# A change to a kernel

A Trainium2 kernel in raw Bass. Each change is traced through the code before it is run; then its result is given, and at the end why.

## The inputs

From the reference program:

~~~python
kernel_name = 'mk_macaron_d1_jaxref_r4_7463c1'
~~~

The reference program's inputs, by name, type and shape:

~~~text
L0_attn_x: float32 [4, 1024, 256]
L0_attn_Wq: float32 [256, 256]
L0_attn_bq: float32 [256]
L0_attn_Wk: float32 [256, 256]
L0_attn_bk: float32 [256]
L0_attn_Wv: float32 [256, 256]
L0_attn_bv: float32 [256]
L0_attn_Wo: float32 [256, 256]
L0_attn_bo: float32 [256]
L0_attn_J_attn: float32 [16, 16, 16]
L0_attn_lambda_attn: float32 []
L0_ffn_Wg: float32 [256, 8]
L0_ffn_W_in: float32 [8, 256, 1024]
L0_ffn_W_out: float32 [8, 512, 256]
~~~

## The kernel

This version passes the check below. Parts that the changes do not touch are left out, as marked.

~~~python
from contextlib import ExitStack
import concourse.bass as bass
from concourse import mybir
F32 = mybir.dt.float32
F32R = mybir.dt.float32r
BF16 = mybir.dt.bfloat16
I32 = mybir.dt.int32
ALU = mybir.AluOpType
ACT = mybir.ActivationFunctionType
AX = mybir.AxisListType
P = 128
BATCH, SEQ, D = 4, 1024, 256
TOK = BATCH * SEQ
NT = TOK // P
KD = D // P
# ... lines 16 to 29 left out
class Kit:
# ... lines 31 to 56 left out
    def sem(self, name):
        return self.ctx.enter_context(self.nc.semaphore(name))
# ... lines 59 to 95 left out
HEADS, HD = 16, 16
GH = 4
NG = HEADS // GH
HP = 32
HV = HD + 1
PACK = 6 * HD
KT = SEQ // P
QC = 512
# ... lines 104 to 120 left out
        a, to = z * APART, z // KD * EXP
# ... lines 122 to 154 left out
def expert_weights(kit, ctx, r):
# ... lines 156 to 160 left out
    held["hi"].append(sb("w_hi1", F32R))
    held["lo"].append(sb("w_lo1", F32R))
# ... lines 163 to 181 left out
def of_heads(o_dram):
    return o_dram.rearrange("g (j r) (a c) -> (g j) r a c", j=GH, a=2)
# ... lines 184 to 189 left out
def load_attended(eng, o, o_dram, i, k, sem):
    b, half = divmod(i, SEQ // QC)
    heads = slice(b * HEADS + k * HEADS_K, b * HEADS + (k + 1) * HEADS_K)
    eng.dma_start(o[:, k, :], of_heads(o_dram)[heads, 0:HD, half, :]).then_inc(sem, 16)
def load_inverses(eng, inv, inv_dram, i, k, sem):
    b, half = divmod(i, SEQ // QC)
    heads = slice(b * HEADS + k * HEADS_K, b * HEADS + (k + 1) * HEADS_K)
# ... lines 197 to 204 left out
def route(kit, c, r, x_dram, wg_dram, w_in_dram, w_out_dram, xn_dram, sum_dram, held, tail=None):
    nc, x, wg = kit.nc, c["x"], c["wg"]
    CH, G = 2, NT // 4
    U = NT // CH
    PIECES = 4
    N = NK // PIECES
    PARTS = [slice(0, U), slice(U, NT)] if r == 0 else [slice(0, U), slice(U, U + U // 2), slice(U + U // 2, NT)]
    H = G // 2
    with ExitStack() as ctx:
# ... lines 214 to 264 left out
        held.update(list_ready=list_ready, w_split=w_split, sums_out=sums_out)
# ... lines 266 to 323 left out
        def vector(dve):
            link = chain(kit, dve, "dve_step")
            def variances(part):
                tiles = PARTS[part]
                variance_of(nc, link, c["stats"][:, tiles, :], [a[:, tiles] for a in tmp], root_ready)
            def deviations(part):
                tiles = PARTS[part]
                rstd_of(nc, link, c["stats"][:, tiles, :], rstd[:, tiles], shift[:, tiles], [a[:, tiles] for a in tmp],
# ... lines 332 to 384 left out
            else:
                nc.vector.memset(lgT_ps[:], 0.0).then_inc(blank, 1)
                for part, tiles in enumerate(PARTS):
                    for t in range(NT)[tiles]:
# ... lines 389 to 391 left out
                    dve.wait_ge(stats_done, tiles.stop)
# ... lines 393 to 395 left out
                    for g in BY_DVE:
                        if tiles.start <= g * 4 < tiles.stop:
# ... lines 398 to 401 left out
            def choose(i):
                tiles = slice(i * U, (i + 1) * U)
                dve.wait_ge(logits_done, (i + 1) * H // CH)
                for k, scores in enumerate((lg[i], left[:])):
                    link(nc.vector.reduce_max(top[:, k, tiles], scores, AX.X))
                    link(nc.vector.tensor_tensor(pick[:], scores, wide(top[:, k, tiles]), ALU.is_ge))
                    link(nc.vector.tensor_tensor(pick[:], pick[:], rank, ALU.mult))
                    link(nc.vector.reduce_max(rk[:, k, tiles], pick[:], AX.X))
                    nc.vector.tensor_tensor(hot_bf[:, k, tiles, :], rank, wide(rk[:, k, tiles]), ALU.is_equal).then_inc(hot_ready, 1)
                    if k == 0:
                        dve.wait_ge(hot_ready, i * TOPK + 1)
                        link(nc.vector.scalar_tensor_tensor(left[:], hot_bf[:, 0, tiles, :], MASKED, lg[i], ALU.mult, ALU.add))
            def centre(i):
                tiles = slice(i * U, (i + 1) * U)
                nc.vector.tensor_tensor(prob[i][:], lg[i], wide(top[:, 0, tiles]), ALU.subtract).then_inc(centred, 1)
                nc.vector.tensor_tensor(behind[i][:], top[:, 1, tiles], top[:, 0, tiles], ALU.subtract).then_inc(centred, 1)
            def weigh(i):
                tiles = slice(i * U, (i + 1) * U)
                dve.wait_ge(powered, (i + 1) * 2)
                link(nc.vector.reduce_sum(den[:], prob[i][:], AX.X))
                link(nc.vector.reciprocal(best[:, 0, tiles], den[:]))
                nc.vector.tensor_tensor(best[:, 1, tiles], behind[i][:], best[:, 0, tiles], ALU.mult).then_inc(weighed, 1)
# ... lines 424 to 463 left out
            def late_columns(z):
                kts = slice(z * N, (z + 1) * N)
# ... lines 466 to 479 left out
            tokens(slice(0, ST), first_ps[:, 0:ST], first_ps[:, ST:])
# ... lines 481 to 483 left out
            tokens(slice(ST, SLOTS), late_ps[:, 0:LATE], late_ps[:, LATE:])
        def scalar(act):
            if r == 0:
                nc.scalar.dma_start(c["wg"][:], wg_dram.rearrange("(k p) e -> p k e", p=P)).then_inc(c["wg_in"], 16)
            def roots(part):
                tiles = PARTS[part]
                act.wait_ge(root_ready, part + 1)
                nc.scalar.activation(rstd[:, tiles], tmp[2][:, tiles], ACT.Sqrt, scale=1.0 / D).then_inc(root_done, 1)
# ... lines 492 to 671 left out
def experts(kit, c, r, w_in_dram, w_out_dram, xn_dram, sum_dram, held):
    nc = kit.nc
    with ExitStack() as ctx:
# ... lines 675 to 830 left out
        def scalar(act):
# ... lines 832 to 837 left out
            def body(i, u, more, first=False):
# ... lines 839 to 850 left out
                def results(ci, some=slice(None)):
# ... lines 852 to 882 left out
                else:
                    results(1, slice(0, -1))
                    gelu(2)
                    results(1, slice(-1, None))
# ... lines 887 to 889 left out
        def tensor(pe):
# ... lines 891 to 901 left out
            def body(i, u, more, first=False):
# ... lines 903 to 923 left out
                def down(ci, some=slice(None)):
# ... lines 925 to 952 left out
                else:
                    down(1, slice(0, -1))
                    up(2)
                    down(1, slice(-1, None))
# ... lines 957 to 962 left out
FIRST_LATER = SEQ // QC
ALL_HALVES = BATCH * SEQ // QC
def projections(kit, ctx, w):
# ... lines 966 to 972 left out
    proj = {"w": w, **weights, "means": means,
            "bias": sb("bias", [P, 3, KD]), "shift": sb("shift", [P, NT]), "rstd": sb("rstd", [P, NT]),
            "vals": sb("vals", [P, NG, U_HALF, GH, HV]),
# ... lines 976 to 983 left out
Q_HI, T_HI, Q_LO, T_LO, K_HI, TK_HI, K_LO, TK_LO = range(8)
HALF, OUTS = GH * HD, 2 * 16
# ... lines 986 to 988 left out
def send_pack(eng, packs, pack, i, g, arrays, out, sides=(0, 1)):
    b, half = divmod(i, SEQ // QC)
    for z in sides:
        eng.dma_start(packs[b * NG + 2 * g + z, :, :, half * QC:(half + 1) * QC].rearrange("a p c -> p a c")[:, arrays, :],
                      pack[z * HALF:(z + 1) * HALF, arrays, :].bitcast(F32)).then_inc(out, 16)
def send_values(eng, v_dram, vals, i, out, groups=range(NG)):
    b, half = divmod(i, SEQ // QC)
    for g in groups:
        eng.dma_start(v_dram[b * NG + g, :, half * U_HALF:(half + 1) * U_HALF, :].rearrange("p t c -> p (t c)"),
# ... lines 998 to 1005 left out
def load_biases(eng, proj):
    w, loaded = proj["w"], proj["rest_in"]
    for m, name in enumerate(("bq", "bk")):
        for k in range(KD):
            eng.dma_start(proj["bias"][:, m, k:k + 1], w[name][k * P:(k + 1) * P].rearrange("(p o) -> p o", o=1)).then_inc(loaded, 16)
    eng.dma_start(proj["bv"][:], w["bv"].partition_broadcast(P)).then_inc(loaded, 16)
    eng.dma_start(proj["lam"][:], w["lam"].partition_broadcast(P)).then_inc(loaded, 16)
def load_group(eng, group, packs, v_dram, gi, sem):
    load_queries_and_keys(eng, group, packs, gi, sem)
    load_values(eng, group, v_dram, gi, sem)
def load_queries_and_keys(eng, group, packs, gi, sem):
    qp, kp, _ = group
    rows = packs.rearrange("n a (r j) c -> n (a r) (j c)", j=GH)[bass.ds(gi, 1), :, :]
    for t, to, at, n in ((qp, 0, 0, 4 * HD), (qp, 4 * HD, 0, 2 * HD), (kp, 0, 4 * HD, 2 * HD), (kp, 2 * HD, 4 * HD, 4 * HD)):
        eng.dma_start(t[to:to + n, :, :].rearrange("p j c -> p (j c)").bitcast(F32),
                      rows[:, at:at + n, :].rearrange("o p c -> (o p) c")).then_inc(sem, 16)
def load_values(eng, group, v_dram, gi, sem):
    eng.dma_start(group[2][:].rearrange("p t h c -> p (t h c)"), v_dram[gi, :, :, :].rearrange("p t c -> p (t c)")).then_inc(sem, 16)
GROUP_LOADS = 5
def group_tiles(kit, ctx, u):
    return (kit.sb(f"a_qp{u}", [PACK + 1, GH, SEQ], F32R, ctx), kit.sb(f"a_kp{u}", [PACK + 1, GH, SEQ], F32R, ctx),
            kit.sb(f"a_vg{u}", [P, KT, GH, HV], F32, ctx))
# ... lines 1028 to 1030 left out
def load_heads_directly(eng, tile, pack, half, arrays, rows, sem):
    for a in arrays:
        for to in rows[a]:
            eng.dma_start(tile[to:to + HD, :, half * QC:(half + 1) * QC].bitcast(F32), pack[0:HALF, a, :].bitcast(F32)).then_inc(sem, 16)
Q_ROWS = {Q_HI: (0, 4 * HD), T_HI: (HD, 5 * HD), Q_LO: (2 * HD,), T_LO: (3 * HD,)}
K_ROWS = {K_HI: (0, 2 * HD), TK_HI: (HD, 3 * HD), K_LO: (4 * HD,), TK_LO: (5 * HD,)}
DIRECT_LOADS = sum(len(to) for rows in (Q_ROWS, K_ROWS) for to in rows.values())
def project(kit, c, passing, proj, sum_dram, packs, v_dram, group, group_in):
    nc, x = kit.nc, c["x"]
    U = QC // P
    BT = NT // BATCH
    STAGES = [(i, g) for g in range(KD) for i in range(FIRST_LATER)]
    n_stages = len(STAGES)
    NY = 3
    with ExitStack() as ctx:
# ... lines 1046 to 1048 left out
        pack = [sb(f"pack{u}", [P, 8, QC], F32R)[:] for u in range(FIRST_LATER)]
        raw = sb("w_raw", [P, PROJ_W + KD * P])
        pack += [sb(f"pack{u}", [P, 8, QC], F32R)[:] for u in range(FIRST_LATER, n_stages)]
        vals = [proj["vals"], sb("vals1", [P, NG, U, GH, HV])]
# ... lines 1053 to 1062 left out
        (stats_done, v_ready, root_ready, root_done, deviated, normed, tposed, x_hi_done, x_lo_done, w_high, w_low,
         y_done, high_q, high_k, high_t, low_q, low_k, low_pool, low_tq, low_t, t_done, v_done, v_read, side_out, late_out) = kit.sems_until(
            passing, "q", "stats_done v_ready root_ready root_done deviated normed tposed x_hi_done x_lo_done w_high w_low "
            "y_done high_q high_k high_t low_q low_k low_pool low_tq low_t t_done v_done v_read side_out late_out")
        v_out = kit.sems_until(passing, "q_v_out", "0 1")
        landed = proj["heads_in"]
        proj["computed"] = [(high_t, n_stages), (low_t, n_stages), (low_pool, 2 + n_stages), (v_ready, 3 + FIRST_LATER * U), (deviated, 3)]
        proj["read"] = [(high_t, n_stages), (high_k, 3 * n_stages), (low_k, n_stages), (low_t, n_stages), (v_read, FIRST_LATER * U)]
        proj["outs"] = [(side_out, FIRST_LATER * 2 * 16), (late_out, FIRST_LATER * 4 * 16), (v_out[1], NG * 16), (v_out[0], NG * 16)]
        PIECES = [(0, U), (U, BT)] + [(BT, 2 * BT), (2 * BT, NT)]
        W_AT = [(m * KD * D, (m + 1) * KD * D) for m in range(3)] + [(PROJ_W, PROJ_W + KD * P)]
        def sync(sp):
# ... lines 1075 to 1081 left out
            reload(1)
            load_weights_of(sp, proj, raw, 1)
            load_weights_of(sp, proj, raw, 3)
            load_biases(sp, proj)
            load_weights_of(sp, proj, raw, 2)
            for z in range(2, len(PIECES)):
                reload(z)
            for n, (i, g) in enumerate(STAGES):
                if n == n_stages - 1:
                    continue
                if n == 2:
                    for half in range(FIRST_LATER):
                        sp.wait_ge(v_ready, 3 + (half + 1) * U)
                        send_values(sp, v_dram, vals[half], half, v_out[half])
                if g == 0:
                    sp.wait_ge(low_q, n + 1)
                    load_heads_directly(sp, group[0], pack[n], i, (Q_HI, Q_LO), Q_ROWS, landed)
                    sp.wait_ge(low_k, n + 1)
                    load_heads_directly(sp, group[1], pack[n], i, (K_HI, K_LO), K_ROWS, landed)
                    sp.wait_ge(low_pool, 2 + n + 1)
                    load_heads_directly(sp, group[1], pack[n], i, (TK_HI, TK_LO), K_ROWS, landed)
                    sp.wait_ge(low_t, n + 1)
                    load_heads_directly(sp, group[0], pack[n], i, (T_HI, T_LO), Q_ROWS, landed)
                    if n == FIRST_LATER - 1:
# ... lines 1106 to 1117 stand in the diff
            pool.wait_ge(v_ready, 2)
            nc.gpsimd.memset(group[1][PACK:PACK + 1, :, :].bitcast(F32), 1.0).then_inc(v_ready, 1)
            pool.wait_ge(v_ready, 3)
            for z, m in ((3, 3), (4, 2)):
                pool.wait_ge(w_high, z)
                a, b = W_AT[m]
                nc.gpsimd.tensor_tensor(w_lo[:, a:b], raw[:, a:b], w_hi[:, a:b].bitcast(F32), ALU.subtract).then_inc(low_pool, 1)
            for n in range(n_stages):
                if n >= FIRST_LATER:
                    pool.wait_ge(high_q, 3 * n + 3)
                    nc.gpsimd.tensor_tensor(tq_lo[n % 2][:], tq[n % 2][:], tq_hi[n % 2][:].bitcast(F32), ALU.subtract).then_inc(low_tq, 1)
                pool.wait_ge(high_k, 3 * n + 3)
                nc.gpsimd.tensor_tensor(pack[n][:, TK_LO, :], tk[n % 2][:], pack[n][:, TK_HI, :].bitcast(F32),
                                        ALU.subtract).then_inc(low_pool, 1)
            for i in range(FIRST_LATER):
                for u in range(U):
                    pool.wait_ge(v_read, i * U + u + 1)
                    some = vals[i][:, :, u, :, 0:HD]
                    nc.gpsimd.tensor_tensor(some, some, bv[:].rearrange("p (g h c) -> p g h c", h=GH, c=HD), ALU.add).then_inc(v_ready, 1)
        def statistics(dve, z):
            dve.wait_ge(proj["x_in"][z], 16)
            for t in range(*PIECES[z]):
                tile_stats(nc, c, t).then_inc(stats_done, 1)
        def variances(dve, link, t0, t1):
            ts = slice(t0, t1)
            dve.wait_ge(stats_done, t1)
            variance_of(nc, link, c["stats"][:, ts, :], [a[:, ts] for a in tmp], root_ready)
        def deviations(dve, link, t0, t1, done):
            ts = slice(t0, t1)
            rstd_of(nc, link, c["stats"][:, ts, :], rstd[:, ts], shift[:, ts], [a[:, ts] for a in tmp], root_done, done).then_inc(deviated, 1)
            dve.wait_ge(deviated, done)
        def roots(act, t0, t1, done):
            act.wait_ge(root_ready, done)
            ts = slice(t0, t1)
            nc.scalar.activation(rstd[:, ts], tmp[2][:, ts], ACT.Sqrt, scale=1.0 / D).then_inc(root_done, 1)
        def vector(dve):
# ... lines 1154 to 1172 left out
            def queries_low(n):
                i, g = STAGES[n]
# ... lines 1175 to 1177 left out
                nc.vector.scalar_tensor_tensor(pack[n][:, Q_LO, :], y_ps[2 * n % NY][:], bias[:, 2, g:g + 1], pack[n][:, Q_HI, :].bitcast(F32),
                                               ALU.add, ALU.subtract).then_inc(low_q, 1)
            def keys_low(n):
                i, g = STAGES[n]
                dve.wait_ge(high_k, 3 * n + 3)
                nc.vector.scalar_tensor_tensor(pack[n][:, K_LO, :], y_ps[(2 * n + 1) % NY][:], bias[:, 1, g:g + 1], pack[n][:, K_HI, :].bitcast(F32),
                                               ALU.add, ALU.subtract).then_inc(low_k, 1)
            def tangents_low(n):
                dve.wait_ge(high_t, n + 1)
                nc.vector.scalar_tensor_tensor(pack[n][:, T_LO, :], t_ps[:], lam[:, 0:1], pack[n][:, T_HI, :].bitcast(F32),
                                               ALU.mult, ALU.subtract).then_inc(low_t, 1)
# ... lines 1189 to 1219 left out
        def scalar(act):
# ... lines 1221 to 1237 left out
            def queries_high(n):
                i, g = STAGES[n]
                y = y_ps[2 * n % NY][:]
                act.wait_ge(y_done, 2 * n + 1)
                nc.scalar.activation(pack[n][:, Q_HI, :], y, ACT.Identity, bias=bias[:, 2, g:g + 1]).then_inc(high_q, 1)
# ... lines 1243 to 1248 left out
            def keys_high(n):
                i, g = STAGES[n]
                y = y_ps[(2 * n + 1) % NY][:]
                act.wait_ge(y_done, 2 * n + 2)
                nc.scalar.activation(pack[n][:, K_HI, :], y, ACT.Identity, bias=bias[:, 1, g:g + 1]).then_inc(high_k, 1)
                if n > 1:
                    act.wait_ge(low_pool, 2 + n - 1)
                nc.scalar.activation(tk[n % 2][:], y, ACT.Tanh, bias=bias[:, 1, g:g + 1]).then_inc(high_k, 1)
                nc.scalar.activation(pack[n][:, TK_HI, :], y, ACT.Tanh, bias=bias[:, 1, g:g + 1]).then_inc(high_k, 1)
            def tangents_high(n):
                act.wait_ge(t_done, n + 1)
                nc.scalar.activation(pack[n][:, T_HI, :], t_ps[:], ACT.Copy, scale=lam[:, 0:1]).then_inc(high_t, 1)
            def values_raw(i):
                for u in range(U):
                    act.wait_ge(v_done, i * U + u + 1)
                    nc.scalar.copy(vals[i][:, :, u, :, 0:HD], v_ps[u % 2][:, 0:D].rearrange("p (g h c) -> p g h c", h=GH, c=HD)).then_inc(v_read, 1)
# ... lines 1265 to 1287 left out
        def tensor(pe):
# ... lines 1289 to 1302 left out
            def queries(n):
                i, g = STAGES[n]
# ... lines 1305 to 1307 left out
                if n > 1:
                    pe.wait_ge(low_k, n - 1)
                split_product(y_ps[2 * n % NY][:], [(wt(a, 0, k, g * P, P), b[i][:, k, :]) for k in range(KD)
                                                    for a, b in ((w_hi, x_hi), (w_hi, x_lo), (w_lo, x_hi))], y_done)
            def keys(n):
                i, g = STAGES[n]
# ... lines 1314 to 1319 left out
            def tangents(n):
                i, g = STAGES[n]
                if n == 0:
                    pe.wait_ge(low_pool, 1)
                else:
                    pe.wait_ge(high_t, n)
                    pe.wait_ge(low_t, n)
# ... lines 1327 to 1329 left out
            def values(i, u):
                if (i, u) == (0, 0):
                    pe.wait_ge(low_pool, 2)
# ... lines 1333 to 1335 left out
                                                    for a, b in ((x_hi, w_hi), (x_lo, w_hi), (x_hi, w_lo))], v_done)
            run(no_values_yet, 16)
            pe.wait_ge(stats_done, U)
            run(no_values_yet, 2)
            pe.wait_ge(root_ready, 1)
            run(no_values_yet, 4)
            transposes(0)
            run(no_values_yet, 5)
            pe.wait_ge(x_hi_done, 1)
            run(no_values_yet, 4)
            queries(0)
            keys(0)
            transposes(1)
            tangents(0)
            queries(1)
            keys(1)
            queries(2)
            tangents(1)
            keys(2)
            queries(3)
            tangents(2)
            keys(3)
            tangents(3)
            for u in range(U):
# ... lines 1360 to 1369 stand in the diff
EARLY = (BATCH - 1) * HEADS * 2
def last_tiles(kit, ctx):
    late = lambda n: [kit.sb(f"p_{n}{z}", [P, KD, QC], F32, ctx) for z in range(2)]
    return {"wo": kit.sb("p_wo", [P, KD, D], F32, ctx), "mean": late("mean"), "inv": late("inv"),
            "mean_third": late("mean_third"), "inv_third": late("inv_third"), "pad": kit.sb("p_pad", [P, 2 * P // 8], F32, ctx)}
def attend(kit, c, proj, sum_dram, packs, v_dram, o_dram, inv_dram, wo_dram, bo_dram, group, group_in):
    nc, x = kit.nc, c["x"]
    GROUPS = BATCH * NG
    NB = 3
    def diagonal(k0):
        return [(k0, 0, 0, QC, 0), (k0 + 3, 7 * P, 3 * P, P, P), (k0 + 1, 4 * P, P, 3 * P, 0)], [(k0 + 2, 0, 2 * P, 2 * P, 0)]
    A0, B0 = diagonal(0)
    A1, B1 = diagonal(4)
    full_pair = lambda k0: [(k0, 0, 0, QC, 0), (k0 + 1, QC, 0, QC, 0)]
    STEPS = [(0, A0), (0, B0), (1, full_pair(0)), (1, full_pair(2)), (1, A1), (1, B1)]
    WIDTH = [1024, 256, 1024, 1024, 1024, 256]
    NS = len(STEPS)
    UNITS = [(0, 0, 1), (3, 0, 4), (1, 0, 2), (4, 0, 3), (2, 0, 3), (5, 0, 4), (4, 3, 2), (6, 0, 4), (5, 4, 2), (7, 0, 4), (6, 4, 3), (7, 4, 4)]
    NU = len(UNITS)
    with ExitStack() as ctx:
        sb = lambda n, s, dt=F32: kit.sb(f"a_{n}", s, dt, ctx)
        ps = lambda n, s: kit.ps(f"a_{n}", s, ctx)
        with ExitStack() as over:
            second = group_tiles(kit, over, 1)
        tail = last_tiles(kit, ctx)
        tiles = [group, second, group_tiles(kit, ctx, 2)]
        qp, kp, vg = zip(*tiles)
        wts = [sb(f"wts{u}", [P, GH, 2 * QC]) for u in range(2)]
        parts = [sb(f"parts{u}", [P, GH, KT, 2]) for u in range(2)]
        tops = [sb(f"tops{u}", [P, GH * KT]) for u in range(2)]
        neg = [c["stats"][:].rearrange("p t s -> p (t s)")[0:GH * KT, 0:P].bitcast(F32R), sb("neg1", [GH * KT, P], F32R)[:]]
# ... lines 1401 to 1409 left out
        pack = room[:, 0:8, :].bitcast(F32R)
        full = [room[:, 8 + z, :] for z in range(4)]
        xh = room[:, 12:14, :].rearrange("p a c -> p (a c)")
        s_ps = [ps(f"s{u}", [P, 2 * QC]) for u in range(2)]
        NM = 3
        m_ps = [ps(f"m{u}", [P, QC])[:] for u in range(NM)] + [s_ps[0][:, QC:], s_ps[1][:, 0:QC], s_ps[1][:, QC:]]
        o_ps = ps("o", [P, QC])
        (made, bo_in, scored, weighed, cleared, mixed, maxed, max_read, topped, turned, negated, o_taken,
         bo_added, sums_in, inverted, inv_out) = kit.sems(
            "a", "made bo_in scored weighed cleared mixed maxed max_read topped turned negated o_taken bo_added sums_in inverted inv_out")
        (normed, tposed, x_hi_done, x_rest, y_done, full_done, xh_in, high, low, t_done, t_full, v_done, v_read, v_out, q_out, k_out, blank) = kit.sems(
            "b", "normed tposed x_hi_done x_rest y_done full_done xh_in high low t_done t_full v_done v_read v_out q_out k_out blank")
        x_back = kit.sems("b_x_back", "0 1 2 3")
        wo_in, averaged, out_done, out_read, stats_done = kit.sems("c", "wo_in averaged out_done out_read stats_done")
        mean_in, tail_in = kit.sems("c_mean_in", "0 1 2 3") * 2, kit.sems("c_tail_in", "0 1")
        loaded = [group_in] + kit.sems("a_loaded", "1 2")
        heads_in = proj["heads_in"]
        row_in = kit.sem("a_row_in")
        stored = kit.sems("a_stored", "0 1")
        NL = GROUP_LOADS
        MIX0, OUT0 = 2, 16
        on_diagonal = lambda s: [b for b in STEPS[s][1] if b[0] // 4 == STEPS[s][0]]
        clears = [sum(len(on_diagonal(z)) for z in range(s)) for s in range(NS + 1)]
        SHARE = [2] * (NS * GH)
        Q, PER_GROUP, LEAD, LAG = NS * GH, GH * NU, NU, 4
        assert len(SHARE) == Q and sum(SHARE) == PER_GROUP
        EVENTS, after_units = [], [0]
# ... lines 1437 to 1443 stand in the diff
            first = PER_GROUP * (g + 1) + LEAD + sum(SHARE[:q])
            at = lambda units: after_units[min(units, len(after_units) - 1)]
            return EVENTS[at(first):at(first + SHARE[q])]
        LATER = range(FIRST_LATER, ALL_HALVES)
        HOSTS = 2 * (len(LATER) - 1)
        INVERT_AT = [10, 12, 14, 16]
        assert len(INVERT_AT) * P == QC
        BO_FROM, BO_TILES = HOSTS + 1, NT // (GROUPS - HOSTS - 2) // 2
        IN_FIRST = {6: (("x", 0), ("x", 1)), 8: (("y", 0, 0),), 10: (("y", 0, 1),), 14: (("v", 0),), 17: (("v", 1),), 21: (("t", 0),),
                    24: (("v", 2),), 27: (("v", 3),), 31: (("y", 1, 0),), 34: (("y", 1, 1),), 54: (("t", 1),)}
        IN_GROUP = ({0: ("x", 0), 3: ("x", 1), 5: ("y", 0, 0), 6: ("y", 0, 1), 13: ("t", 0), 18: ("v", 0), 21: ("v", 1), 23: ("v", 2)},
                    {5: ("y", 1, 0), 6: ("y", 1, 1), 9: ("v", 3), 15: ("t", 1)},
                    {0: ("x", 0), 3: ("x", 1), 7: ("y", 0, 0), 9: ("y", 0, 1), 14: ("t", 0), 18: ("v", 0), 21: ("v", 1), 23: ("v", 2)})
        def half_in(g):
            return FIRST_LATER + 1 + g // 2
        def project_at(g, q):
            if g == GROUPS - 1:
                return [("o", q)] if q < IN_ATTENTION else []
            what = IN_GROUP[2 if g == 0 else g % 2].get(q) if 0 <= g < HOSTS else None
            return [what[:1] + (half_in(g),) + what[1:]] if what else []
        def first_events():
            some = []
            for at, event in enumerate(EVENTS[:after_units[PER_GROUP + LEAD]]):
                some += [what[:1] + (FIRST_LATER,) + what[1:] for what in IN_FIRST.get(at, ())]
                some.append(event)
            return some
        ORDER = first_events()
        for g in range(GROUPS):
# ... lines 1472 to 1486 left out
        def groups(body):
            for g in range(GROUPS):
                body(g, g % NB)
        def sync(sp):
            def next_groups(g, u):
                sp.wait_ge(mixed, MIX0 + (g + 1) * NS)
                load_group(nc.sync, tiles[u], packs, v_dram, g + NB, loaded[u])
            for ch in range(2):
                sp.sem_inc(stored[ch], OUT0)
            def packs_out(i, g):
                sp.wait_ge(low, nth(i, g) * 5 + 4)
                send_pack(sp, packs, pack, i, g, slice(K_HI, 8), k_out)
                sp.wait_ge(low, nth(i, g) * 5 + 5)
                send_pack(sp, packs, pack, i, g, slice(0, K_HI), q_out)
            def values_out(i):
                sp.wait_ge(v_read, (i + 1 - FIRST_LATER) * U_HALF)
                send_values(sp, v_dram, vals, i, v_out)
            def next_half(i):
                sp.wait_ge(tposed, nth(i))
                load_half(sp, xh, sum_dram, i, xh_in)
            def all_out(i):
                sp.wait_ge(q_out, nth(i + 1) * OUTS)
                sp.wait_ge(k_out, nth(i + 1) * OUTS)
                sp.wait_ge(v_out, (i + 1 - FIRST_LATER) * NG * 16)
            for done, n in proj["computed"]:
                sp.wait_ge(done, n)
            sp.wait_ge(heads_in, FIRST_LATER * DIRECT_LOADS * 16)
            sp.wait_ge(proj["side_out"], FIRST_LATER * 2 * 16)
            load_queries_and_keys(sp, tiles[1], packs, 1, loaded[1])
# ... lines 1516 to 1524 stand in the diff
                sp.wait_ge(out, n)
            load_group(nc.sync, tiles[2], packs, v_dram, 2, loaded[2])
            packs_out(FIRST_LATER, 1)
            for g in range(HOSTS):
                i = half_in(g)
                if g % 2 == 0:
                    packs_out(i, 0)
                    if i + 1 in LATER:
                        next_half(i + 1)
                else:
                    values_out(i)
                    packs_out(i, 1)
                    all_out(i)
                next_groups(g, g % NB)
            sp.dma_start(bo[:], bo_dram.partition_broadcast(P)).then_inc(bo_in, 16)
            for q in range(4):
                rows = slice(q * TOK // 4, (q + 1) * TOK // 4)
                sp.dma_start(x[:, q * NT // 4 * D:(q + 1) * NT // 4 * D].rearrange("p (t d) -> p t d", d=D),
                             sum_dram[rows, :].rearrange("(t p) d -> p t d", p=P)).then_inc(x_back[q], 16)
            def all_stored(n):
                for ch in range(2):
                    sp.wait_ge(stored[ch], OUT0 + n * 16)
            def load_heads(i):
# ... lines 1548 to 1552 left out
            for g in range(HOSTS, GROUPS - NG - 1):
                next_groups(g, g % NB)
            for i in range(2):
                load_heads(i)
            all_stored(GROUPS - NG)
            sp.dma_start(sums, of_heads(o_dram)[0:EARLY // 2, HD, :, :]).then_inc(sums_in, 16)
            next_groups(GROUPS - NG - 1, (GROUPS - NG - 1) % NB)
# ... lines 1560 to 1566 left out
            next_groups(GROUPS - NG, (GROUPS - NG) % NB)
# ... lines 1568 to 1570 left out
            sp.wait_ge(mixed, MIX0 + (GROUPS - 2) * NS)
# ... lines 1572 to 1575 left out
            all_stored(GROUPS - 2)
# ... lines 1577 to 1588 left out
            all_stored(GROUPS)
        def gpsimd(pool):
# ... lines 1591 to 1597 left out
            pool.wait_ge(proj["side_out"], FIRST_LATER * 2 * 16)
# ... lines 1599 to 1608 left out
            def queries(i, g):
                if nth(i, g):
                    pool.wait_ge(q_out, nth(i, g) * OUTS)
                split(i, g, ((1, full[0], pack[:, Q_HI, :], pack[:, Q_LO, :]),))
            def keys(i, g):
# ... lines 1614 to 1616 left out
                split(i, g, ((2, full[2], pack[:, K_HI, :], pack[:, K_LO, :]), (3, full[3], pack[:, TK_HI, :], pack[:, TK_LO, :])))
            def tangents(i, g):
                pool.wait_ge(t_full, nth(i, g) + 1)
                split(i, g, ((4, full[1], pack[:, T_HI, :], pack[:, T_LO, :]),))
# ... lines 1621 to 1649 left out
            def body(g, u):
                for s in range(NS):
                    for z, (kt, col, q0, w, lead) in enumerate(on_diagonal(s)):
                        if z == 0:
                            pool.wait_ge(weighed, 2 + g * NS * GH + (s + 1) * GH)
                            kit.part(pool)
                        block_w = wts[(u * NS + s) % 2][:, :, col:col + P]
                        nc.gpsimd.affine_select(out=block_w, in_=block_w, compare_op=ALU.is_ge, fill=0.0, base=0,
                                                pattern=[[0, GH], [1, P]], channel_multiplier=-1).then_inc(cleared, 1)
# ... lines 1659 to 1662 left out
                    if s == 1:
                        if g < HOSTS:
                            rest_of_half(half_in(g), g % 2)
                        if g >= GROUPS - 3:
                            for z in range(2):
                                average((g - GROUPS + 3) * 2 + z)
                        if g == GROUPS - 1:
                            for z in range(2):
                                average_tail(z)
                    if s == (1 if g < GROUPS - 3 else NS - 1) and BO_FROM <= g < GROUPS - 1:
# ... lines 1673 to 1675 left out
        def vector(dve):
            dve.wait_ge(made, 1)
            dve.sem_inc(turned, 2)
            def norm(i):
                dve.wait_ge(xh_in, (i - FIRST_LATER) * 16)
                for u in range(U_HALF):
                    t = i * U_HALF + u
                    here = xh[:, u * D:(u + 1) * D]
                    nc.vector.tensor_scalar(here, here, proj["rstd"][:, t:t + 1],
                                            proj["shift"][:, t:t + 1], ALU.mult, ALU.add).then_inc(normed, 1)
            def rest_of_x(i, k, at):
                dve.wait_ge(x_hi_done, nth(i, k) + 1)
                nc.vector.tensor_tensor(x_lo[:, k, :], m_ps[at][:], x_hi[:, k, :].bitcast(F32), ALU.subtract).then_inc(x_rest, 1)
            def add_bias(i, u, at):
                if nth(i):
                    dve.wait_ge(v_out, (i - FIRST_LATER) * NG * 16)
                else:
                    dve.wait_ge(proj["values_out"][0], NG * 16)
                dve.wait_ge(v_done, (i - FIRST_LATER) * U_HALF + u + 1)
                nc.vector.tensor_tensor(vals[:, :, u, :, 0:HD], m_ps[at][:, 0:D].rearrange("p (g h c) -> p g h c", h=GH, c=HD),
                                        bv[:].rearrange("p (g h c) -> p g h c", h=GH, c=HD), ALU.add).then_inc(v_read, 1)
            def top_of(n):
                dve.wait_ge(max_read, (n + 1) * PER_GROUP)
                dve.wait_ge(turned, n + 1)
                nc.vector.reduce_max(tops[n % 2][:], parts[n % 2][:].rearrange("p h t z -> p (h t) z"), AX.X).then_inc(topped, 1)
# ... lines 1701 to 1707 stand in the diff
                dve.wait_ge(maxed, m + 1)
                width, part = tiles_in * P, min(first, 1)
                top, products = parts[n % 2][:, h, qt, part:part + 1], m_ps[at][:, 0:width]
                if qt + 1 == first + tiles_in:
                    kit.part(dve)
                    nc.vector.tensor_tensor_reduce(products, products, c["mask"][:, QC - width:], 1.0, MASKED,
# ... lines 1714 to 1720 stand in the diff
                    dve.wait_ge(row_in, GROUPS * 16)
                if t % BO_TILES == 0:
                    dve.wait_ge(bo_added, t // BO_TILES + 1)
                dve.wait_ge(out_done, t + 1)
                xt = x[:, t * D:(t + 1) * D]
                nc.vector.tensor_tensor(xt, m_ps[at][:, 0:D], xt, ALU.add).then_inc(out_read, 1)
                dve.wait_ge(out_read, t + 1)
                tile_stats(nc, c, t).then_inc(stats_done, 1)
            def step(some):
                for event in some:
                    if kind(event) == "o":
                        add_out(event[1], bank(event))
                    elif kind(event) == "max":
                        seen(*event, bank(event))
                    elif kind(event) == "v":
                        add_bias(*event[1:], bank(event))
                    elif kind(event) == "t" and event[2] == KD - 1 and event[1] + 1 in LATER and nth(event[1]):
                        norm(event[1] + 1)
            def late(some):
                for event in some:
                    if kind(event) == "x":
                        rest_of_x(*event[1:], bank(event))
            nc.vector.memset(o_ps[:], 0.0).then_inc(blank, 1)
# ... lines 1744 to 1746 left out
            for g in range(GROUPS):
                for q in range(Q):
# ... lines 1749 to 1751 left out
                    if g == GROUPS - NG and q in INVERT_AT:
# ... lines 1753 to 1755 left out
                    if (g, q) == (GROUPS - 1, 4):
# ... lines 1757 to 1759 left out
        def scalar(act):
# ... lines 1761 to 1763 left out
            def negate(n, h):
# ... lines 1765 to 1767 left out
                nc.scalar.activation(neg[n % 2], m_ps[bank((n, h, None))][0:GH * KT, 0:P], ACT.Copy, scale=-1.0).then_inc(negated, 1)
            def row(n, h):
                act.wait_ge(negated, n + 1)
                nc.scalar.dma_start(qp[n % NB][PACK:PACK + 1, :, :].rearrange("o h c -> o (h c)").bitcast(F32), neg[n % 2].bitcast(F32)).then_inc(row_in, 16)
# ... lines 1772 to 1796 left out
                    act.wait_ge(v_done, (i - FIRST_LATER) * U_HALF)
                act.wait_ge(tposed, nth(i, k) + 1)
                nc.scalar.copy(x_hi[:, k, :], m_ps[at][:]).then_inc(x_hi_done, 1)
            def projected(some):
                for event in some:
                    if kind(event) == "x":
                        high_of_x(*event[1:], bank(event))
                    elif kind(event) == "y":
                        queries_or_keys(*event[1:], bank(event))
                    elif kind(event) == "t":
                        tangents(*event[1:], bank(event))
                        if event[1:] == (FIRST_LATER, KD - 1):
                            second_normed()
            def second_normed():
                act.wait_ge(xh_in, 16)
                for u in range(U_HALF):
                    t = (FIRST_LATER + 1) * U_HALF + u
                    nc.scalar.activation(xh[:, u * D:(u + 1) * D], xh[:, u * D:(u + 1) * D], ACT.Identity,
                                         bias=proj["shift"][:, t:t + 1], scale=proj["rstd"][:, t:t + 1]).then_inc(normed, 1)
            def body(g, u):
                for s in range(NS):
                    for j in range(GH):
                        q = s * GH + j
                        act.wait_ge(scored, g * NS * GH + q + 1)
                        if j == 0:
                            act.wait_ge(mixed, g * NS + s + 1)
                        w = WIDTH[s]
                        nc.scalar.activation(wts[(u * NS + s) % 2][:, j, 0:w], s_ps[q % 2][:, 0:w], ACT.Exp).then_inc(weighed, 1)
                        if s == 2 and j == 3:
                            take(g, 0)
                        if s == 3 and j == 0:
                            store(g, 0)
                        for n, h, z in (events(g, q - 1) if q else events(g - 1, Q - 1) if g else []):
                            if z is None:
                                row(n, h)
                        for n, h, z in events(g, q):
                            if z is None:
                                negate(n, h)
                        if q:
                            projected(project_at(g, q - 1))
                take(g, 1)
                store(g, 1)
            for u in range(U_HALF):
                t = FIRST_LATER * U_HALF + u
                nc.scalar.activation(x[:, t * D:(t + 1) * D], x[:, t * D:(t + 1) * D], ACT.Identity,
                                     bias=proj["shift"][:, t:t + 1], scale=proj["rstd"][:, t:t + 1]).then_inc(normed, 1)
            for event in first_events():
                if kind(event) == "turn":
                    negate(*event[:2])
                    row(*event[:2])
                projected([event])
            groups(body)
        def tensor(pe):
            for read, n in proj["read"]:
# ... lines 1851 to 1856 left out
            def was_read(last):
# ... lines 1858 to 1860 left out
                elif what == "max":
                    pe.wait_ge(max_read, last[0] * PER_GROUP + last[1] * NU + last[2] + 1)
# ... lines 1863 to 1880 left out
                    last = nc.tensor.transpose(m_ps[at][:, u * P:(u + 1) * P], rows[:, u * D + k * P:u * D + (k + 1) * P], c["ident"][:])
                last.then_inc(tposed, 1)
            def queries_or_keys(i, g, m, at):
                if (g, m) == (0, 0):
                    pe.wait_ge(x_rest, nth(i + 1))
                split_product(m_ps[at][:], [(wt(a, m, k, g * P, P), b[:, k, :]) for k in range(KD)
                                            for a, b in ((w_hi, x_hi), (w_hi, x_lo), (w_lo, x_hi))]).then_inc(y_done, 1)
            def tangents(i, g, at):
                pe.wait_ge(low, nth(i, g) * 5 + 1)
                split_product(m_ps[at][:], [(jt(w_hi, g), tq_hi[:]), (jt(w_hi, g), tq_lo[:]), (jt(w_lo, g), tq_hi[:])]).then_inc(t_done, 1)
            def values(i, u, at):
                split_product(m_ps[at][:, 0:D], [(a[:, k, u * P:(u + 1) * P], wt(b, 2, k, 0, D)) for k in range(KD)
                                                 for a, b in ((x_hi, w_hi), (x_lo, w_hi), (x_hi, w_lo))]).then_inc(v_done, 1)
            def out_tile(t, at):
                if t == 0:
                    pe.wait_ge(wo_in, 16)
                if t % U_HALF == 0:
                    pe.wait_ge(averaged, t // U_HALF + 1)
                project_tile(nc.tensor, m_ps[at][:, 0:D], means[t // U_HALF], tail["wo"], t % U_HALF).then_inc(out_done, 1)
            def projected(event):
                free_bank(event)
                {"x": turn_x, "y": queries_or_keys, "t": tangents, "v": values, "o": out_tile}[event[0]](*event[1:], bank(event))
            def max_unit(n, h, z):
                qt, first, tiles_in = UNITS[z]
# ... lines 1905 to 1911 stand in the diff
                                 kp[n % NB][0:PACK, h, first * P:first * P + stream], start=True, stop=True).then_inc(maxed, 1)
            def turn(n, h):
                pe.wait_ge(topped, n + 1)
                free_bank((n, h, None))
                nc.tensor.transpose(m_ps[bank((n, h, None))][0:GH * KT, 0:P], tops[n % 2][:], c["ident"][:]).then_inc(turned, 1)
            def ahead(some):
                for event in some:
                    if kind(event) == "turn":
                        turn(*event[:2])
                    elif kind(event) == "max":
                        max_unit(*event)
                    else:
                        projected(event)
            run = lambda n: keep_running(nc.tensor, c, s_ps[0][:], n)
            def ahead_of_scores(some):
                run(6)
                for event, after in zip(some, some[1:] + [None]):
                    ahead([event])
                    if kind(event) == "x" and kind(after) != "x":
                        run(4)
            def score(g, u, s, j):
                ch, blocks = STEPS[s]
                q = s * GH + j
                if q == 0:
                    pe.wait_ge(row_in, (g + 1) * 16)
                pe.wait_ge(weighed, g * NS * GH + q + 1)
                for kt, col, q0, w, lead in blocks:
                    at = ch * QC + q0
                    last = nc.tensor.matmul(s_ps[q % 2][:, col - lead:col + w], kp[u][:, j, kt * P:(kt + 1) * P],
                                            qp[u][:, j, at - lead:at + w], start=True, stop=True)
                last.then_inc(scored, 1)
# ... lines 1943 to 1949 stand in the diff
                    if kt // 4 == ch:
                        pe.wait_ge(cleared, g * clears[NS] + clears[s + 1])
                    for j in range(GH):
                        pe.wait_ge(weighed, 2 + g * NS * GH + s * GH + j + 1)
                        last = nc.tensor.matmul(o_ps[j * HP:j * HP + HV, q0:q0 + w], vg[u][:, kt, j, :],
                                                wts[(u * NS + s) % 2][:, j, col:col + w], start=(kt == 0),
                                                stop=(kt == ch * 4 + 2), skip_group_check=True)
                if done:
                    last.then_inc(mixed, 1)
            def body(g, u):
                if g == 1:
                    pe.wait_ge(made, 2)
                for s in range(NS):
                    for j in range(GH):
                        q = s * GH + j
                        to_come = events(g, q)
                        ahead(to_come[:1])
                        score(g, u, s, j)
                        ahead(to_come[1:2])
                        if s:
                            blocks = STEPS[s - 1][1]
                            when = {1: (3,), 2: (1, 3), 3: (2, 3)}[len(blocks)]
                            part = {j_: blocks[n:n + 1] if n + 1 < len(when) else blocks[n:] for n, j_ in enumerate(when)}.get(j)
# ... lines 1973 to 1984 left out
def program(nc, x, w, out):
    with ExitStack() as ctx:
        kit = Kit(nc, ctx)
        c = constants(kit)
        scratch = lambda name, shape: nc.dram_tensor(name, shape, F32, kind="Internal").ap()
        xn_dram = scratch("normalized", (TOK, ROW))
        sum_dram = scratch("sums", (TOK, D))
        packs = scratch("packs", (BATCH * NG, 8, GH * HD, SEQ))
        v_dram = scratch("values", (BATCH * NG, P, KT, GH * HV))
# ... lines 1994 to 2027 left out
        with ExitStack() as passing:
            with ExitStack() as attention:
# ... lines 2030 to 2033 left out
                projected = project(kit, c, passing, proj, sum_dram, packs, v_dram, group, group_in)
                attended, tail = attend(kit, c, proj, sum_dram, packs, v_dram, o_dram, inv_dram, w["WoT"], w["bo"], group, group_in)
# ... lines 2036 to 2058 left out
def kernel(**inputs):
# ... lines 2060 to 2068 left out
    by_row = np.arange(D).reshape(NG, GH, HD).transpose(0, 2, 1).reshape(-1)
    for n in ("q", "k"):
        arrays[f"W{n}T"], arrays[f"b{n}"] = arrays[f"W{n}T"][:, by_row], arrays[f"b{n}"][by_row]
    blocks = np.zeros((NG, HD, GH, NG, HD, GH), np.float32)
    for h in range(HEADS):
        blocks[h // GH, :, h % GH, h // GH, :, h % GH] = a("L0_attn_J_attn")[h]
# ... lines 2075 to 2083 left out
~~~

## The check

Each version is built for the chip and then run in the instruction-level simulator with its race detector on. The run must end, and the outputs must be finite and agree with the reference within bounds. A version can fail by a data race, a semaphore race, a deadlock, NaN or inf, wrong values, a read of memory that it has not written, or a refusal by the build. The simulator fills memory that was never written with NaN and refuses most reads of bytes that still belong to an earlier tile.

## Change 1, to the kernel above

~~~diff
--- before.py
+++ after.py
@@ -1106,12 +1106,6 @@
                         for half in range(FIRST_LATER):
                             send_pack(sp, packs, pack[half], half, g, slice(K_HI, 8), side_out, (1,))
                             send_pack(sp, packs, pack[half], half, g, slice(0, K_HI), side_out, (1,))
-                else:
-                    sp.wait_ge(low_k, n + 1)
-                    sp.wait_ge(low_pool, 2 + n + 1)
-                    send_pack(sp, packs, pack[n], i, g, slice(K_HI, 8), late_out)
-                    sp.wait_ge(low_t, n + 1)
-                    send_pack(sp, packs, pack[n], i, g, slice(0, K_HI), late_out)
         def gpsimd(pool):
             for z in range(2):
                 nc.gpsimd.memset(vals[z][:, :, :, :, HD:HD + 1], 1.0).then_inc(v_ready, 1)
@@ -1360,10 +1354,10 @@
                 values(0, u)
             for u in range(U):
                 values(1, u)
-        def last_packs(sp):
-            i, g = STAGES[-1]
-            send_pack(sp, packs, pack[-1], i, g, slice(K_HI, 8), late_out)
-            send_pack(sp, packs, pack[-1], i, g, slice(0, K_HI), late_out)
+        def last_packs(sp, n):
+            i, g = STAGES[n]
+            send_pack(sp, packs, pack[n], i, g, slice(K_HI, 8), late_out)
+            send_pack(sp, packs, pack[n], i, g, slice(0, K_HI), late_out)
         proj["last_packs"], proj["values_out"], proj["side_out"] = last_packs, v_out, side_out
         functions = {"sync": sync, "gpsimd": gpsimd, "vector": vector, "scalar": scalar, "tensor": tensor}
     return functions
@@ -1437,7 +1431,9 @@
         for k in range(GROUPS * PER_GROUP + LAG):
             if k < GROUPS * PER_GROUP:
                 EVENTS.append((k // PER_GROUP, k % PER_GROUP // NU, k % NU))
-            if k >= LAG and (k - LAG) % PER_GROUP == PER_GROUP - 1:
+            if k == PER_GROUP - 1:
+                EVENTS.append((0, GH - 1, None))
+            if k >= PER_GROUP + LAG and (k - LAG) % PER_GROUP == PER_GROUP - 1:
                 EVENTS.append(((k - LAG) // PER_GROUP, GH - 1, None))
             after_units.append(len(EVENTS))
         def events(g, q):
@@ -1516,9 +1512,10 @@
             for out in proj["values_out"]:
                 sp.wait_ge(out, NG * 16)
             load_values(sp, tiles[0], v_dram, 0, loaded[0])
-            load_values(sp, tiles[1], v_dram, 1, loaded[1])
-            proj["last_packs"](sp)
+            load_values(sp, tiles[1], v_dram, 1, loaded[0])
             next_half(FIRST_LATER + 1)
+            proj["last_packs"](sp, FIRST_LATER)
+            proj["last_packs"](sp, FIRST_LATER + 1)
             packs_out(FIRST_LATER, 0)
             values_out(FIRST_LATER)
             for out, n in proj["outs"]:
@@ -1701,7 +1698,7 @@
             def seen(n, h, z, at):
                 qt, first, tiles_in = UNITS[z]
                 m = n * PER_GROUP + h * NU + z
-                if n and (h, z) == (0, 2):
+                if n > 1 and (h, z) == (0, 2):
                     top_of(n - 1)
                 if n > 1 and (h, z) == (0, 0):
                     dve.wait_ge(topped, n - 1)
@@ -1714,7 +1711,7 @@
                                                    ALU.add, ALU.max, top).then_inc(max_read, 1)
                 else:
                     nc.vector.reduce_max(top, products, AX.X).then_inc(max_read, 1)
-                if m == GROUPS * PER_GROUP - 1:
+                if m in (PER_GROUP - 1, GROUPS * PER_GROUP - 1):
                     top_of(n)
             def add_out(t, at):
                 if t == 0:
@@ -1905,7 +1902,7 @@
                 if n == 0 and (h, z) == (0, 0):
                     pe.wait_ge(heads_in, FIRST_LATER * DIRECT_LOADS * 16)
                 if n and (h, z) == (0, 0):
-                    pe.wait_ge(loaded[n % NB], (n // NB * NL + (NL if n % NB else 1)) * 16)
+                    pe.wait_ge(loaded[n % NB], (n // NB * NL + (2, NL - 1, NL)[n % NB]) * 16)
                 free_bank((n, h, z))
                 stream = max(tiles_in, 2) * P
                 nc.tensor.matmul(m_ps[bank((n, h, z))][:, 0:stream], qp[n % NB][0:PACK, h, qt * P:(qt + 1) * P],
@@ -1943,7 +1940,7 @@
             def mix(g, u, s, blocks, done):
                 ch = STEPS[s][0]
                 if (g, s) == (0, 0):
-                    pe.wait_ge(loaded[0], 16)
+                    pe.wait_ge(loaded[0], 2 * 16)
                 for kt, col, q0, w, lead in blocks:
                     if kt == 0:
                         pe.wait_ge(o_taken, 1 + g * 2 + ch)
~~~

### Trace

1. Hunks in order.
 - Project sync: drops the `else` branch, with waits on `low_k`, `low_pool`, `low_t` and the two sends of `pack[2]` on `late_out`.
 - `last_packs(sp, n)`: takes a stage number; reads `pack[n]`, raises `late_out`.
 - `EVENTS`: the turn of group 0 is placed at k=47 instead of k=51.
 - Attend sync: values of group 1 now raise `loaded[0]`; `next_half(3)` precedes the sends; both `last_packs` calls follow.
 - `seen`: `top_of(0)` moves from unit (1,0,2) to m=47.
 - `max_unit`: the wait adds 2, 4 or 5 loads by slot.
 - `mix`: the first wait becomes 32 on `loaded[0]`.

2. Constants: KD=2, FIRST_LATER=2, so STAGES is (0,0),(1,0),(0,1),(1,1). GROUPS=16, NB=3, NL=5, NU=12, PER_GROUP=48, LEAD=12, LAG=4.

3. Does the removed branch lose a producer wait? Stage 2 waited for `low_k` 3, `low_pool` 5 and `low_t` 3. Attend sync, before any send, runs `for done, n in proj["computed"]` with `high_t` 4, `low_t` 4, `low_pool` 6. `pack[2]` and `pack[3]` are written by ACT (the HI arrays), DVE (Q_LO, K_LO, T_LO) and Pool (TK_LO). The Pool's fourth stage increment makes 2+4=6, covering stage 2. `tangents_low(2)` needs `high_t` 3, and PE issues `tangents(2)` after `keys(2)`. The missing name is `low_k`: K_LO and T_LO are both DVE work, and the Trainium skill's PSUM page describes the VectorE queue as strict FIFO. Where `keys_low(2)` is called relative to `tangents_low` is left out. A direct printed line exists too: `queries(3)` has `pe.wait_ge(low_k, n - 1)`, i.e. 2, which covers only stages 0 and 1. `keys(3)` is left out. However, `y_ps` rotates through three banks: `keys(2)` uses 5%3=2, and `tangents(3)` is a later stage than `keys_low(2)`. Stage 2 sits one stage further behind the `low_t` 4 wait than stage 3, which rests on that same wait.

4. Does `late_out` still reach its total? Each `last_packs` makes two `send_pack` calls of two sides: 4 x 16 = 64. Two calls give 128, and `proj["outs"]` waits `FIRST_LATER * 4 * 16` = 128. Indices 2 and 3 select (0,1) and (1,1), the two halves of packs 2 and 3. Group 2's `load_group` comes after the outs loop, so its DRAM read is ordered. Group 1 reads pack 1, sent on `side_out` and waited at 64. Both are closed.

5. Can the later send of `pack[2]` meet a new writer of its bytes? Attend tiles may reuse project space. The old send was issued without a following `late_out` wait until the outs loop, so nothing before that loop could be ordered after its completion by printed lines. The loads of tiles[1] and the `xh` load sat before that loop in both versions. Tiles[2] is loaded after it. The Pool's lines 1599 to 1608 are left out, so its own waits cannot be read. Nothing printed gives a writer that the later issue newly exposes.

6. Could moving `next_half(3)` ahead of the sends close a cycle? It waits `tposed` at `nth(3)`, which are the two transposes of half 2, placed at event 6. They need ACT's normalised `x`, a free bank, and so `max_read` from DVE for the first units. DVE begins with `dve.wait_ge(made, 1)`. If the Pool needed `late_out` before that first increment, SP would never send. The printed Pool wait at the start of its attend part is `proj["side_out"]` at 64, raised by project's own sync, not `late_out`. The only printed consumer of `late_out` is SP's outs loop, after both sends. Neither event 6 nor its predecessors touch groups 1 or 2. No cycle appears.

7. `EVENTS` by hand: k=0..47 append units of group 0, and k=47 also appends (0,3,None) at index 48. k=51 fails `k >= 52`. k=99 gives 95%48=47 and appends turn 1; k=771 gives 767 and appends turn 15. Sixteen turns, each once. Units from k=52 keep their indices: unit 53 is still event 54, so ("t",1) stays put. `after_units[60]` is 61 in both versions, so the turn remains in `first_events`.

8. Tops: m=47 calls `top_of(0)` after the reduction that brings `max_read` to 48; `turned` was preset to 2, so its wait of 1 passes. n=1 no longer calls it at (0,2), and n=2 calls `top_of(1)`. n=15 calls `top_of(14)`, and m=767 calls `top_of(15)`: 16 increments, none doubled. The reuse wait at n=2, `topped` 1, is met; at n=3, `topped` 2 follows `top_of(1)`. PE's turn(0) waits `topped` 1 right after unit 47 is issued; DVE needs only `maxed` 48 from PE. No later PE event is required, so no deadlock.

9. Does the earlier negation hurt? `neg[0]` aliases `c["stats"]`. Project's statistics are earlier DVE work, and ACT's negate follows turn 0, which follows DVE's `topped`. Row 0 then goes to qp[0] row 96, while the direct loads fill rows 0 to 95. Bank choice for shifted units 48 to 51 is in left-out lines; PE, DVE and ACT all call the same `bank(event)`, and PE calls `free_bank` before the turn.

10. Counts of `loaded`. Slot 0: values 0 and 1 give 32; group 3 adds 80, making 112 = (5+2)*16. At n=15: 25+2=27 loads, matching groups 3, 6, 9, 12, 15 plus two. Slot 1: four loads, 64 for n=1; n=4 waits (5+4)*16=144, and 64+80=144. Slot 2: 80 at n=2, 160 at n=5. All exact.

11. Could the shared semaphore be met by the wrong DMA? The Trainium skill's DMA page warns that two DMAs in flight on one semaphore make an intermediate count meaningless. Here the first `mix` waits 32, the full sum of both. The next increments come from group 3, issued only after `mixed` reaches 2+6, beyond that wait. PE reads `vg[1]` at g=1 later in its own stream, so the 32 wait covers it although `loaded[1]` no longer does. The `loaded[1]` wait of 64 precedes group 4's load, gated by `mixed` 14.

12. Weighing: every visible total and order balances. The riskiest new access is the delayed DMA read of `pack[2]`; `proj["computed"]` orders it after its producers, and the outs loop at 128 orders tiles[2] after it. Residual doubt lies in unseen Pool waits and bank assignment. The forecast is a pass.

Verdict before the run: it passes the check (chance of passing: 80 in 100).

### Result

The version failed with a data race.

~~~text
RaceCondition: Single-core race (core 0)
WRITE(a_wts0) without proper synchronization with prior op READ(q_pack3) that updates q_late_out to 80, but this WRITE only waited on q_late_out >= 0. The prior op is SDMA packets on HWDGE queue of SP (qSPDynamicHW) engines 0,1,2,3,4,5,6,7,8,9,10,11,12,13,14,15 (#91 on engine 0).
Prior Instruction I-4908 :  SP DMACopy out=[dt.float32@packs_set+1311232:[[1024, 64], [65536, 4], [1, 512]]] in=[dt.float32@q_pack3_set+2048:[[4096, 64], [512, 4], [1, 512]]] queue=qSPDynamicHW mode=Copy oob_is_err=True cce_op=AluOpType.bypass single_packet=False ant_dge_precooked=False  update:S[q_late_out]+=16
Current Instruction I-8436 : ACT Activation wait:S[a_mixed]>=1 out=[dt.float32@a_wts0_set:[[4096, 128], [1, 1024]]] in=[dt.float32@a_s0_psum_set:[[1024, 128], [1, 1024]], 0, 1, 0] func=ActivationFunctionType.Exp  update:S[a_weighed]++1
~~~

## Trying a fix

ACT's first write of `wts[0]`, waiting `mixed` 1, is unordered after a read of `pack[3]`; the two tiles evidently share bytes. `late_out` 80 is 64 from `last_packs(sp, FIRST_LATER)` plus 16 from stage 3's first send, K_HI onward, side 0. SP's later wait for 128 does not hold ACT. Before the change `next_half(FIRST_LATER + 1)` followed the `pack[3]` sends on the SP queue. Within one ring a later packet's write follows an earlier packet's read, and `second_normed` waits `xh_in` 16 before `groups(body)`, so the `xh` load carried the order to ACT. The change put `next_half` ahead of the sends, and `xh_in` then covers neither call. A repair must order both packs' reads before that wait. Restoring only this order does so without another wait; an ACT wait on `late_out` would also do. No other printed place has this slip.

~~~diff
--- before.py
+++ after.py
@@ -1514,7 +1514,7 @@
             load_values(sp, tiles[0], v_dram, 0, loaded[0])
             load_values(sp, tiles[1], v_dram, 1, loaded[0])
-            next_half(FIRST_LATER + 1)
             proj["last_packs"](sp, FIRST_LATER)
             proj["last_packs"](sp, FIRST_LATER + 1)
+            next_half(FIRST_LATER + 1)
             packs_out(FIRST_LATER, 0)
             values_out(FIRST_LATER)
~~~

With both `last_packs` calls ahead of the `xh` load, `xh_in` 16 again follows the reads of `pack[3]`, provided the load uses the same rings, as the passing version suggests. `late_out` still totals 128, and no wait or space is added. The sends no longer wait for `tposed`, so no cycle arises. The remaining risk is an unseen writer over `pack[2]`, whose sends still start later than originally, or a fault hidden behind this one in the moved turn. Chance of passing: 84 in 100.

The patched version passed the check.

The run bears out the order: with both `last_packs` calls ahead of `next_half(FIRST_LATER + 1)` the check passes, though the patched version was not run on a chip. It cures the fault. It gives up the early issue of the `xh` load and keeps the rest of the change. That this load uses the sends' rings rests on the left-out lines of `load_half`, a guess the cause does not mark. The try's sentence that a repair "must order both packs' reads before that wait" is too strict. The reads need only be ordered before ACT's first write of their bytes, as its own alternative of an ACT wait on `late_out` shows, and the message reports only a read of `pack[3]`. The printed code shows no other place to mend.

## Why change 1 failed

The Trainium skill's DMA page gives the rule: on one engine's queue, when a later descriptor completes, earlier ones have finished reading, though not writing. That is enough for a source about to be overwritten, and it holds within one ring only. Before the change ACT had no wait on the sends' own semaphore either. Its wait for the load queued behind them protected the bytes.

A chip could be harmed: a read that comes late would store softmax weights as part of the keys.

The trace in hindsight. The forecast of the trace was wrong. Step 5 asked whether a new writer could meet the delayed read and concluded "Nothing printed gives a writer that the later issue newly exposes". It held that, without a `late_out` wait, no printed line before the outs loop could order anything after the sends. That overlooked queue order through another semaphore. It also looked only at `pack[2]`, while the sends of `pack[3]` moved behind `next_half` too.

Step 6 examined `next_half` ahead of the sends only for a cycle. `second_normed` is reached from `("t", 1)` at event 54, just before the group bodies. Asking there which reads its wait had covered would have exposed the loss.

Step 12 carried the error on: it said that every visible order balances, and it named the delayed read of `pack[2]` as the riskiest, while the reported read is of `pack[3]`.

Step 3 also rests its `low_k` closure on a call order that the printed lines do not establish; the message does not blame it. The recounted event and load totals hold, and the patched version passes with them unchanged.

To carry over. When a DMA is moved behind another on one queue, list the engines that wait on the other's semaphore and check whether they relied on it to know that the moved DMA had finished reading an SBUF source they later overwrite.
